# A change to a kernel

A Trainium2 kernel in raw Bass. Each change is traced through the code before it is run; then its result is given, and at the end why.

## The kernel

This version passes the check below. Parts that the changes do not touch are left out, as marked.

~~~python
from contextlib import ExitStack
import concourse.bass as bass
from concourse import mybir
F32 = mybir.dt.float32
F32R = mybir.dt.float32r
# ... lines 6 to 11 stand in the diff
P = 128
D = 256
KT = D // P
NB = 2
S = 1024
T = NB * S
NT = T // P
CH = 512
NCH = T // CH
M = 77
H = 16
# ... lines 23 to 25 left out
WIN = 64
WINQ = P + WIN
# ... lines 28 to 38 left out
def sems(nc, names):
    return named(**{n: nc.alloc_semaphore(f"{n}_{tag()}") for n in names.split()})
def sbuf(nc, st, name, shape, dt=F32):
    return st.enter_context(nc.sbuf_tensor(f"{name}_{tag()}", shape, dt))
def psum(nc, st, name, shape, dt=F32):
    return st.enter_context(nc.psum_tensor(f"{name}_{tag()}", shape, dt))
def over(ap, n):
    return ap.unsqueeze(1).broadcast_to([ap.shape[0], n, ap.shape[1]])
def last(ap, n):
    return ap.unsqueeze(2).broadcast_to([ap.shape[0], ap.shape[1], n])
def setup(nc, env, dram):
    with ExitStack() as st:
        s = sems(nc, "loaded cleared shaped")
        block = st.enter_context(nc.Block())
        @block.sync
        def _(sp):
            sp.dma_start(env.xT[:, :, :], dram.xT.rearrange("(k p) t -> p k t", p=P)).then_inc(s.loaded, 16)
            sp.dma_start(env.ctxT[:, :, :], dram.ctxT.rearrange("(k p) t -> p k t", p=P)).then_inc(s.loaded, 16)
            sp.wait_ge(s.loaded, 32)
        @block.gpsimd
        def _(pool):
            tiles = (env.ident, env.identb, env.causal_qk, env.causal_kq, env.window_qk, env.window_kq)
            for t in tiles:
                pool.memset(t[:, :], 0.0).then_inc(s.cleared, 1)
# ... lines 63 to 69 stand in the diff
            pool.affine_select(out=env.causal_qk[:, :], in_=env.causal_qk[:, :], compare_op=ALU.is_ge, fill=MASKED,
                               base=0, pattern=[[-1, P]], channel_multiplier=1).then_inc(s.shaped, 1)
            pool.affine_select(out=env.causal_kq[:, :], in_=env.causal_kq[:, :], compare_op=ALU.is_ge, fill=MASKED,
                               base=0, pattern=[[1, P]], channel_multiplier=-1).then_inc(s.shaped, 1)
            pool.affine_select(out=env.window_qk[:, :], in_=env.window_qk[:, :], compare_op=ALU.is_ge, fill=MASKED,
# ... lines 75 to 81 stand in the diff
                               base=WIN - 1, pattern=[[-1, WINQ]], channel_multiplier=1).then_inc(s.shaped, 1)
def residual_norm(nc, env, branch_matmuls=None, branch=None, bias=None):
    TC = CH // P
    with ExitStack() as st:
        s = sems(nc, "y_ready summed mean_ready centred squared var_ready rooted inverted spread rstd_ready normed")
        y_ps = psum(nc, st, "y_ps", [P, 2, KT, CH])
        mean_ps = psum(nc, st, "mean_ps", [P, CH])
        var_ps = psum(nc, st, "var_ps", [P, 2, TC])
        rstd_ps = psum(nc, st, "rstd_ps", [P, 2, CH])
        dev = sbuf(nc, st, "dev", [P, NCH, KT, CH])
        sq = sbuf(nc, st, "sq", [P, 2, KT, CH])
        std = sbuf(nc, st, "std", [P, NCH, TC])
        rstd = sbuf(nc, st, "rstd", [P, NCH, TC])
        diag = sbuf(nc, st, "diag", [P, 2, TC, P])
        block = st.enter_context(nc.Block())
        @block.tensor
        def _(pe):
            for n in range(NCH + 3):
# ... lines 100 to 112 left out
                if 2 <= n <= NCH + 1:
                    m = n - 2
                    pe.wait_ge(s.squared, m + 1)
                    if m >= 1:
                        pe.wait_ge(s.rooted, m)
# ... lines 118 to 122 left out
                if n >= 3:
                    m = n - 3
                    pe.wait_ge(s.spread, m + 1)
                    if m >= 2:
                        pe.wait_ge(s.normed, m - 1)
# ... lines 128 to 132 left out
        def _(act):
            for n in range(NCH):
                act.wait_ge(s.centred, n + 1)
                if n >= 2:
                    act.wait_ge(s.var_ready, n - 1)
                act.activation(sq[:, n % 2], dev[:, n], ACT.Square).then_inc(s.squared, 1)
                act.wait_ge(s.var_ready, n + 1)
                act.activation(std[:, n, :], var_ps[:, n % 2, :], ACT.Sqrt, bias=env.eps[:, 0:1]).then_inc(s.rooted, 1)
        @block.vector
        def _(dve):
            for n in range(NCH + 3):
                if n < NCH:
# ... lines 145 to 150 left out
                    if bias is None:
                        dve.tensor_tensor(x, y, x, ALU.add).then_inc(s.summed, 1)
                    else:
                        for k in range(KT):
                            add = dve.scalar_tensor_tensor(out=x[:, k], in0=y[:, k], scalar=bias[:, k:k + 1],
                                                           in1=x[:, k], op0=ALU.add, op1=ALU.add)
                        add.then_inc(s.summed, 1)
                if 1 <= n <= NCH:
                    m = n - 1
                    dve.wait_ge(s.mean_ready, m + 1)
                    dve.tensor_tensor(dev[:, m], env.xT[:, :, m * CH:(m + 1) * CH], over(mean_ps[:, :], KT),
                                      ALU.subtract).then_inc(s.centred, 1)
                if 2 <= n <= NCH + 1:
                    m = n - 2
                    dve.wait_ge(s.rooted, m + 1)
                    dve.reciprocal(rstd[:, m, :], std[:, m, :]).then_inc(s.inverted, 1)
# ... lines 167 to 171 left out
                if n >= 3:
                    m = n - 3
                    dve.wait_ge(s.rstd_ready, m + 1)
                    dve.tensor_tensor(env.xT[:, :, m * CH:(m + 1) * CH], dev[:, m], over(rstd_ps[:, m % 2, :], KT),
                                      ALU.mult).then_inc(s.normed, 1)
FF = 1024
NS = 10
def butterfly_stage(eng, y, tmp, coef, stride, step, n0):
# ... lines 180 to 183 left out
    for i in range(2):
        eng.tensor_tensor(pairs(tmp, i), pairs(y, 1 - i), pairs(par, i), ALU.mult).then_inc(step, 1)
    eng.wait_ge(step, n0 + 2)
    eng.tensor_tensor(y, y, own, ALU.mult).then_inc(step, 1)
    eng.wait_ge(step, n0 + 3)
    eng.tensor_tensor(y, y, tmp, ALU.add).then_inc(step, 1)
    eng.wait_ge(step, n0 + 4)
    return n0 + 4
def down_stages(nc, dram, down, first, n):
    s = sems(nc, "down_loaded coef_d0 coef_d1 d_step")
# ... lines 194 to 201 left out
    def run(pool):
        if first == 0:
            pool.wait_ge(s.down_loaded, 16)
        done = 0
        for i in range(n):
            pool.wait_ge(coef_ready[i % 2], 16 * (i // 2 + 1))
            done = butterfly_stage(pool, down.w[:, :, :], down.tmp[:, :, :], down.coef[:, i % 2], 2 ** (NS - 1 - first - i),
                                   s.d_step, done)
    return load, run
def min_gru(nc, env, dram, beside):
    with ExitStack() as st:
# ... lines 213 to 223 left out
        hid = sbuf(nc, st, "hid", [P, 2, S])
# ... lines 225 to 227 left out
            def _(sp):
                for n in "fih":
                    sp.dma_start(w[n][:, :], dram["w_" + n]).then_inc(s.loaded, 16)
                beside[0](sp)
            @block.gpsimd
            def _(pool):
                beside[1](pool)
# ... lines 235 to 305 left out
        residual_norm(nc, env, branch=h_out)
def wide_cross(nc, env, dram, beside):
    scale = float(32 ** -0.5)
    NK = NB * M
    HT = NT // NB
# ... lines 311 to 317 left out
        keep = sbuf(nc, st, "keep", [M, 1])
# ... lines 319 to 321 left out
        sc = sbuf(nc, st, "sc", [P, HT, M])
        rowmax = sbuf(nc, st, "rowmax", [P, NB, HT])
# ... lines 324 to 337 left out
            def _(sp):
                sp.dma_start(wkT[:, :, :], dram.wkT.rearrange("(k p) n -> p k n", p=P)).then_inc(s.loaded, 16)
                sp.dma_start(wq[:, :, :], dram.wq.rearrange("(k p) n -> p k n", p=P)).then_inc(s.loaded, 16)
                sp.dma_start(wvT[:, :, :], dram.wvT.rearrange("(k p) n -> p k n", p=P)).then_inc(s.loaded, 16)
                sp.dma_start(projT[:, :, :], dram.projT.rearrange("(k p) n -> p k n", p=P)).then_inc(s.loaded, 16)
                sp.dma_start(proj_b[:, :], dram.proj_b).then_inc(s.loaded, 16)
                sp.dma_start(mask_i[:, :], dram.mask.rearrange("(m a) -> m a", a=1)).then_inc(s.loaded, 16)
                beside[0](sp)
            @block.gpsimd
            def _(pool):
                beside[1](pool)
# ... lines 349 to 393 left out
            def _(act):
                for b in range(NB):
                    act.wait_ge(s.sub_done, b + 1)
                    act.activation(pr[:, b], sc[:, :, :], ACT.Exp, scale=scale).then_inc(s.exp_done, 1)
                for i in range(NT):
                    act.wait_ge(s.out_ready, i + 1)
                    act.activation(o[:, i, :], out_ps[:, i % 2, 0:D], ACT.Copy).then_inc(s.out_kept, 1)
# ... lines 401 to 439 left out
        residual_norm(nc, env, branch_matmuls=proj, bias=proj_b)
def butterfly_ffn(nc, env, dram, down):
    F = FF
    NF = F // P
# ... lines 444 to 478 left out
            def _(act):
                act.activation(x_hi[:, :, :], env.xT[:, :, :], ACT.Copy).then_inc(s.x_hi_done, 1)
                act.wait_ge(s.con_ready, 1)
                act.activation(con_hi[:, :, :], con_ps[:, :, :], ACT.Copy).then_inc(s.con_hi_done, 1)
                act.wait_ge(s.u_step, 4 * NS)
                act.activation(up_hi[:, :, :], up_w[:, :, :], ACT.Copy).then_inc(s.up_hi_done, 1)
# ... lines 485 to 502 left out
            def _(pool):
                pool.wait_ge(s.row_loaded, 16)
                n = 0
                for i in range(NS):
                    pool.wait_ge(coef_ready[i % 3], 16 * (i // 3 + 1))
                    n = butterfly_stage(pool, brow[:, :].unsqueeze(1), tmp_b[:, :].unsqueeze(1), coef_u[0:1, i % 3], 2 ** i, s.b_step, n)
            @block.tensor
            def _(pe):
                for f in range(NF):
                    for k in range(KT):
                        mm = pe.transpose(con_ps[:, f, k * P:(k + 1) * P], down.w[:, k, f * P:(f + 1) * P], env.ident[:, :])
                mm.then_inc(s.con_ready, 1)
                pe.wait_ge(s.b_step, 4 * NS)
                for f in range(NF):
                    mm = pe.matmul(bias_ps[:, f:f + 1], brow[:, f * P:(f + 1) * P], env.ident[0:1, 0:1], start=True, stop=True)
                mm.then_inc(s.bias_ready, 1)
# ... lines 519 to 552 left out
            def _(act):
                for i in range(NCH * NF):
                    n, f = i // NF, i % NF
                    act.wait_ge(s.hid_ready, i + 1)
                    if i >= 4:
                        act.wait_ge(s.lo_done, i - 3)
                    act.activation(lift[:, i % 4, :], hid_ps[:, i % 4, :], ACT.Gelu, bias=up_b[:, f:f + 1])\
                       .then_inc(s.gelu_done, 1)
# ... lines 561 to 575 left out
        residual_norm(nc, env, branch=y, bias=y_bias)
# ... lines 577 to 583 left out
        tiles = [(j, max(lo, j * P), min(hi, j * P + WINQ)) for j in range(S // P)]
# ... lines 585 to 589 left out
        if kind in ("full", "causal"):
# ... lines 591 to 598 left out
def attention(nc, env, dram, kind, scale, mask=None):
# ... lines 600 to 769 left out
                def turn(gu):
                    g = gu * per_unit + len(pieces)
                    pe.wait_ge(s.max_done, g - MAXB + 1)
                    pe.wait_ge(s.neg_ready, gu + 1)
                    pe.transpose(max_ps[0:HU * S // P, g % MAXB, 0:P], negc[:, :], env.ident[:, :]).then_inc(s.max_ready, 1)
# ... lines 775 to 974 left out
        residual_norm(nc, env, branch_matmuls=project, bias=bo)
# ... lines 976 to 980 left out
        s = sems(nc, "loaded")
        block = inner.enter_context(nc.Block())
        @block.sync
        def _(sp):
            for b in range(NB):
                sp.dma_start(raw_qk[:, b], m_qk(b)).then_inc(s.loaded, 16)
                sp.dma_start(raw_kq[:, b], m_kq(b)).then_inc(s.loaded, 16)
        @block.vector
        def _(dve):
            dve.wait_ge(s.loaded, 64)
            for b in range(NB):
                dve.tensor_scalar(t.qk[:, b], raw_qk[:, b], 0, value, op, ALU.mult)
                dve.tensor_scalar(t.kq[:, b], raw_kq[:, b].broadcast_to([M, S]), 0, value, op, ALU.mult)
    return t
def moe(nc, env, dram, E, F, topk, glu, score, shared, per=1):
    NF = per * F // P
# ... lines 997 to 1000 left out
    biased = "b1" in dram
    NW = 2 if glu else 1
    NWE = NW * KT * per * F + NF * D
    R = 2 if glu else 4
    with ExitStack() as st:
        y = sbuf(nc, st, "y", [P, KT, T])
        y_bias = sbuf(nc, st, "y_bias", [P, KT])
        with ExitStack() as inner:
# ... lines 1009 to 1042 left out
            def up_w(w, slot, a, kk, f):
                at = (a * KT + kk) * per * F + f * P
                return w[:, slot, at:at + P]
            def down_w(w, slot, f, m):
                at = NW * KT * per * F + f * D + m * P
                return w[:, slot, at:at + P]
# ... lines 1049 to 1059 left out
            def _(sp):
# ... lines 1061 to 1070 left out
                for c in range(T // CT):
                    def turn(k, e, slot, uses):
# ... lines 1073 to 1091 left out
            def _(pool):
# ... lines 1093 to 1098 left out
                pool.affine_select(out=before[:, :, :], in_=before[:, :, :], compare_op=ALU.is_gt, fill=0.0, base=0,
                                   pattern=[[1, E], [-1, E]], channel_multiplier=0).then_inc(s.before_ready, 1)
                pool.wait_ge(s.before_ready, 1)
                for c in range(T // CT):
                    def turn(k, e, slot, uses):
                        pool.wait_ge(w_ready[slot], uses * (16 * (NW + 1)))
                        pool.wait_ge(s.y_done, k * HV)
                        pool.tensor_tensor(w_hi[:, slot, :], raw[:, slot, :], env.ones[:, 0:1].broadcast_to([P, NWE]),
                                           ALU.mult).then_inc(s.w_hi_done, 1)
                        pool.wait_ge(s.w_hi_done, k + 1)
                        pool.tensor_tensor(w_lo[:, slot, :], raw[:, slot, :], w_hi[:, slot, :].bitcast(F32), ALU.subtract)\
                            .then_inc(s.w_split, 1)
                        pool.wait_ge(s.w_split, k + 3)
                    turns(pool, c * NG, turn)
            @block.tensor
            def _(pe):
# ... lines 1115 to 1126 left out
                for c in range(T // CT):
# ... lines 1128 to 1138 left out
                    def down(k, slot, half, opens, closes):
                        pe.wait_ge(s.mul_done, (k * HV + half) * NF + (NF + 4))
                        for m in range(KT):
                            for f in range(NF):
                                for i, (w, h) in enumerate(((w_hi, hid_hi), (w_hi, hid_lo), (w_lo, hid_hi))):
                                    mm = pe.matmul(y_ps[:, half, m, :], down_w(w, slot, f, m), h[:, half, f, :],
                                                   start=(opens and f == 0 and i == 0), stop=(closes and f == NF - 1 and i == 2),
                                                   skip_group_check=True)
# ... lines 1147 to 1149 left out
                    if "b2" in dram:
                        for half in range(HV):
                            for m in range(KT):
                                pe.matmul(y_ps[:, half, m, :], b2[:, m * P:(m + 1) * P],
                                          gT[:, c * CT + half * CH:c * CT + (half + 1) * CH], start=True, stop=False,
                                          skip_group_check=True)
# ... lines 1156 to 1158 left out
                    def turn(k, e, slot, uses):
                        pe.wait_ge(s.w_split, k + 3)
                        hidden(k, slot, 0)
                        if not first[0]:
                            down(k - 1, 1 - slot, 1, opens_with and first_down[0], False)
                            first_down[0] = False
                        hidden(k, slot, 1)
                        down(k, slot, 0, opens_with and first[0], False)
                        first[0] = False
# ... lines 1168 to 1171 left out
            def _(act):
                for k in range(KT):
                    act.activation(x_hi[:, k, :], env.xT[:, k, :], ACT.Copy).then_inc(s.x_hi_ready, 1)
                act.wait_ge(s.chain, 3 if score == "softmax" else 1)
                act.activation(sc[:, :, :], sc[:, :, :], ACT.Exp if score == "softmax" else ACT.Sigmoid).then_inc(s.acted, 1)
                for c in range(T // CT):
                    def turn(k, e, slot, uses):
                        if biased:
                            act.wait_ge(g_ready[slot], uses * (16 * 2))
                        for half in range(HV):
                            for f in range(NF):
                                n = (k * HV + half) * NF + f
                                act.wait_ge(s.hid_ready, n + 1)
                                act.wait_ge(s.mul_done, n + 1)
                                ins = hid_ps[:, bank(slot, half, f, R), 0, :]
                                out = lift[:, bank(slot, half, f, 4), :]
                                if glu:
                                    act.activation(out, ins, ACT.Silu).then_inc(s.act_ready, 1)
                                else:
                                    act.activation(out, ins, ACT.Gelu, bias=b1[:, slot, f:f + 1]).then_inc(s.act_ready, 1)
                    turns(act, c * NG, turn)
            @block.vector
            def _(dve):
                done = [0]
                def link(ins):
                    done[0] += 1
                    ins.then_inc(s.chain, 1)
                    dve.wait_ge(s.chain, done[0])
                dve.wait_ge(s.loaded, 16 * loads)
# ... lines 1201 to 1208 left out
                for k in range(KT):
                    dve.wait_ge(s.x_hi_ready, k + 1)
                    dve.tensor_tensor(x_lo[:, k, :], env.xT[:, k, :], x_hi[:, k, :].bitcast(F32), ALU.subtract).then_inc(s.x_lo_ready, 1)
                dve.wait_ge(s.acted, 1)
# ... lines 1213 to 1227 left out
                dve.tensor_tensor(sc[:, :, :], sc[:, :, :], last(total[:, :], E), ALU.mult).then_inc(s.gate_ready, 1)
                dve.wait_ge(s.turned, 1)
                dve.tensor_copy(gT[:, :], gT_ps).then_inc(s.kept, 1)
                for c in range(T // CT):
                    def turn(k, e, slot, uses):
                        dve.wait_ge(g_ready[slot], uses * (16 * (1 + biased)))
                        for half in range(HV):
                            dve.wait_ge(s.y_done, k * HV + (half + 1))
                            for f in range(NF):
                                n = (k * HV + half) * NF + f
                                dve.wait_ge(s.act_ready, n + (1 if glu else R + 1))
                                up = lift[:, bank(slot, half, f, 4), :]
                                if glu:
                                    dve.tensor_tensor(up, up, hid_ps[:, bank(slot, half, f, R), 1, :], ALU.mult).then_inc(s.hid_free, 1)
                                    dve.wait_ge(s.hid_free, n + (R + 1))
                                dve.tensor_tensor(up, up, gate[:, slot, f * per // NF, half * CH:(half + 1) * CH], ALU.mult).then_inc(s.gated, 1)
                                dve.wait_ge(s.gated, n + 1)
                                dve.tensor_copy(hid_hi[:, half, f, :], up).then_inc(s.hid_hi_done, 1)
                                dve.wait_ge(s.hid_hi_done, n + 1)
                                dve.tensor_tensor(hid_lo[:, half, f, :], up, hid_hi[:, half, f, :].bitcast(F32), ALU.subtract)\
                                   .then_inc(s.mul_done, 1)
                    turns(dve, c * NG, turn)
                    dve.wait_ge(s.y_done, (c + 1) * NG * HV + 2)
                    for half in range(HV):
# ... lines 1252 to 1257 stand in the diff
    def space(prefix):
# ... lines 1259 to 1268 stand in the diff
        setup(nc, env, space("in_"))
        def pad_attention():
            def pad_mask(b):
                return d["pad_mask"][b].unsqueeze(0).unsqueeze(0).broadcast_to([P, S // P, M])
            with ExitStack() as ms:
                t = mask_tiles(nc, ms, env, pad_mask, lambda b: d["pad_mask"][b].unsqueeze(1), 1, U8,
                               ALU.not_equal, MASKED, "pad")
                attention(nc, env, group("L2x_"), "xmask", float(8 ** -0.5), t)
        def masked_attention():
            with ExitStack() as ms:
                t = mask_tiles(nc, ms, env, lambda b: d["mask_qk"][b].rearrange("(t p) m -> p t m", p=P),
                               lambda b: d["mask_kq"][b], S, I32, ALU.is_equal, NEG, "seen")
                attention(nc, env, group("L3x_"), "xmask", float(HD ** -0.5), t)
        def layer0():
            with ExitStack() as ws:
                down = named(w=sbuf(nc, ws, "down_w", [P, KT, FF]), tmp=sbuf(nc, ws, "down_tmp", [P, KT, FF]),
                             coef=sbuf(nc, ws, "down_coef", [P, 2, 2, FF]))
                weights = group("L0f_")
                min_gru(nc, env, group("L0a_"), down_stages(nc, weights, down, 0, NS // 2))
                wide_cross(nc, env, space("L0x_"), down_stages(nc, weights, down, NS // 2, NS - NS // 2))
                butterfly_ffn(nc, env, space("L0f_"), down)
        plan = [
# ... lines 1291 to 1303 stand in the diff
                stage()
        with nc.Block() as block:
            @block.sync
            def _(sp):
                sp.dma_start(out.rearrange("(k p) t -> p k t", p=P), env.xT[:, :, :]).then_inc(stored, 16)
                sp.wait_ge(stored, 16)
def layouts(i):
    import numpy as np
    c = np.ascontiguousarray
    a = {n: np.asarray(x) for n, x in i.items()}
    r = {}
    def columns(b):
        return c(np.swapaxes(b.reshape(*b.shape[:-1], -1, P), -1, -2))
# ... lines 1317 to 1356 left out
    for n in ("q", "k"):
        w, bias = a["L2_xattn_W" + n], a["L2_xattn_b" + n]
        big, bb = np.zeros((D, H, HD), w.dtype), np.zeros((H, HD), bias.dtype)
        hq = w.shape[1] // (H // 2)
        big[:, :, :hq] = np.repeat(w.reshape(D, H // 2, hq), 2, 1)
        bb[:, :hq] = np.repeat(bias.reshape(H // 2, hq), 2, 0)
        r["L2x_W" + n], r["L2x_b" + n] = big.reshape(D, D), columns(bb.reshape(D))
    r["L2x_Wv"] = np.eye(D, dtype=np.float32)
    r["L2x_Wo"] = paired_rows(np.eye(D, dtype=np.float32))
    def grouped(shared, experts, per, rows):
        w = np.concatenate([shared[None], experts])
# ... lines 1368 to 1376 stand in the diff
        r["L2f_" + n] = grouped(a["L2_ffn_" + sm].reshape(a["L2_ffn_" + m].shape[1:]), a["L2_ffn_" + m], 3, rows)
# ... lines 1378 to 1386 stand in the diff
    import concourse.bacc as bacc
    from concourse.bass_utils import run_bass_kernel_spmd
    nc = bacc.Bacc("TRN2", target_bir_lowering=False, num_devices=1)
    arrays, aps = {}, {}
# ... lines 1391 to 1398 stand in the diff
    decoder(nc, aps, out)
    r = run_bass_kernel_spmd(nc, [arrays], core_ids=[0])
    return np.ascontiguousarray(r.results[0]["out_dram"].T).reshape(NB, S, D)
~~~

## The check

Each version is built for the chip and then run in the instruction-level simulator with its race detector on. The run must end, and the outputs must be finite and agree with the reference within bounds. A version can fail by a data race, a semaphore race, a deadlock, NaN or inf, wrong values, a read of memory that it has not written, or a refusal by the build. The simulator fills memory that was never written with NaN and refuses most reads of bytes that still belong to an earlier tile.

## Change 1, to the kernel above

~~~diff
--- before.py
+++ after.py
@@ -6,6 +6,7 @@
 BF16 = mybir.dt.bfloat16
 I32 = mybir.dt.int32
 U8 = mybir.dt.uint8
+U32 = mybir.dt.uint32
 ALU = mybir.AluOpType
 ACT = mybir.ActivationFunctionType
 AX = mybir.AxisListType
@@ -63,7 +64,10 @@
             pool.memset(env.avg[:, :], 1.0 / D).then_inc(s.cleared, 1)
             pool.memset(env.eps[:, :], EPS).then_inc(s.cleared, 1)
             pool.memset(env.ones[:, :], 1.0).then_inc(s.cleared, 1)
-            pool.wait_ge(s.cleared, len(tiles) + 3)
+            pool.memset(env.after[:, :], -1.0).then_inc(s.cleared, 1)
+            pool.wait_ge(s.cleared, len(tiles) + 4)
+            pool.affine_select(out=env.after[:, :], in_=env.after[:, :], compare_op=ALU.is_ge, fill=0.0, base=0,
+                               pattern=[[-1, P]], channel_multiplier=1).then_inc(s.shaped, 1)
             for t in (env.ident, env.identb):
                 pool.affine_select(out=t[:, :], in_=t[:, :], compare_op=ALU.not_equal, fill=1.0, base=0,
                                    pattern=[[-1, P]], channel_multiplier=1).then_inc(s.shaped, 1)
@@ -75,7 +79,7 @@
                                base=-1, pattern=[[1, WINQ]], channel_multiplier=-1).then_inc(s.shaped, 1)
             pool.affine_select(out=env.window_kq[:, :], in_=env.window_kq[:, :], compare_op=ALU.is_ge, fill=MASKED,
                                base=0, pattern=[[1, WINQ]], channel_multiplier=-1).then_inc(s.shaped, 1)
-            pool.wait_ge(s.shaped, 6)
+            pool.wait_ge(s.shaped, 7)
             pool.affine_select(out=env.window_qk[:, :], in_=env.window_qk[:, :], compare_op=ALU.is_ge, fill=MASKED,
                                base=WIN, pattern=[[-1, WINQ]], channel_multiplier=1).then_inc(s.shaped, 1)
             pool.affine_select(out=env.window_kq[:, :], in_=env.window_kq[:, :], compare_op=ALU.is_ge, fill=MASKED,
@@ -1252,6 +1256,382 @@
                         at = c * CT + half * CH
                         dve.tensor_copy(y[:, :, at:at + CH], y_ps[:, half]).then_inc(s.chunk_done, 1)
         residual_norm(nc, env, branch=y, bias=y_bias if "bs2" in dram else None)
+def routed_moe(nc, env, dram, E, K, F, glu, shared):
+    NF = F // P
+    NW = 2 if glu else 1
+    TB = P
+    NBLK = (T * K + E * (TB - 1)) // TB
+    NWE = NW * KT * F + NF * D
+    biased = not glu
+    ROW = NWE + (NF if biased else 0)
+    WB = 4
+    XB = 4
+    TE = NT * E
+    GT = 4
+    XO = E
+    with ExitStack() as st:
+        xl = sbuf(nc, st, "xl", [P, NT, 2 * E + D])
+        z = sbuf(nc, st, "z", [P, NT, D])
+        wi = sbuf(nc, st, "wi", [P, KT, P + E])
+        rb = sbuf(nc, st, "rb", [P, E])
+        b2 = sbuf(nc, st, "b2", [E, D])
+        sc = sbuf(nc, st, "sc", [P, NT, E])
+        rowmax = sbuf(nc, st, "rowmax", [P, NT])
+        top = sbuf(nc, st, "top", [P, NT, 8])
+        topi = sbuf(nc, st, "topi", [P, NT, 8], U32)
+        total = sbuf(nc, st, "total", [P, NT])
+        g = sbuf(nc, st, "g", [P, NT, K])
+        idf = sbuf(nc, st, "idf", [P, NT, K])
+        eq = sbuf(nc, st, "eq", [P, NT, K, E])
+        prod = sbuf(nc, st, "prod", [P, NT, K, E])
+        sel = sbuf(nc, st, "sel", [P, E, NT])
+        fresh = sbuf(nc, st, "fresh", [P, E, NT])
+        upto = sbuf(nc, st, "upto", [P, E, NT])
+        cnt_i = sbuf(nc, st, "cnt_i", [P, E], I32)
+        cnt = sbuf(nc, st, "cnt", [P, E])
+        end = sbuf(nc, st, "end", [P, E])
+        begin = sbuf(nc, st, "begin", [P, E])
+        slot_f = sbuf(nc, st, "slot_f", [P, NT, K])
+        slot = sbuf(nc, st, "slot", [P, NT, K], U32)
+        e_id = sbuf(nc, st, "e_id", [P, E])
+        blk = sbuf(nc, st, "blk", [1, NBLK])
+        past = sbuf(nc, st, "past", [1, NBLK, E])
+        owner_f = sbuf(nc, st, "owner_f", [1, NBLK])
+        owner = sbuf(nc, st, "owner", [1, NBLK], I32)
+        dense = sbuf(nc, st, "dense", [P, NT, E])
+        gT = sbuf(nc, st, "gT", [E, T])
+        w = sbuf(nc, st, "w", [P, WB, ROW])
+        xb = sbuf(nc, st, "xb", [P, XB, D])
+        xbT = sbuf(nc, st, "xbT", [P, 2, KT, TB])
+        act = sbuf(nc, st, "act", [P, 2, NF, CH if shared else TB])
+        hid = sbuf(nc, st, "hid", [P, 2, NF, CH if shared else TB])
+        yb = sbuf(nc, st, "yb", [P, 4, D])
+        yg = sbuf(nc, st, "yg", [P, NT, K, D])
+        sw = sbuf(nc, st, "sw", [P, NWE if shared else 1])
+        stat = sbuf(nc, st, "stat", [P, NT, 6])
+        mv = sbuf(nc, st, "mv", [P, NT, 2])
+        std = sbuf(nc, st, "std", [P, NT])
+        rstd = sbuf(nc, st, "rstd", [P, NT])
+        xn = xl[:, :, XO:XO + D]
+        A = psum(nc, st, "A", [P, 4, CH])
+        B = psum(nc, st, "B", [P, 2, CH])
+        C = psum(nc, st, "C", [P, 2, CH])
+        s = sems(nc, "loaded shared_loaded filled wi_ready turned xl_kept chain acted sel_ready ranked slots_ready owner_ready "
+                     "dense_ready gT_ready gT_kept z_ready z_added "
+                     "s_up s_act s_hid scattered w0 w1 w2 w3 x0 x1 x2 x3 t_ready t_kept up_ready act_ready "
+                     "hid_ready down_done y_kept stored0 stored1 stored2 stored3 got0 got1 got2 got3 "
+                     "mixed measured rooted normed spun kept")
+        w_ready = (s.w0, s.w1, s.w2, s.w3)
+        x_ready = (s.x0, s.x1, s.x2, s.x3)
+        stored = (s.stored0, s.stored1, s.stored2, s.stored3)
+        got = (s.got0, s.got1, s.got2, s.got3)
+        loads = 1 + biased * 2
+        xs, ys = env.xs_dram, env.ys_dram
+        block = st.enter_context(nc.Block())
+        def up_w(src, a, k, f):
+            at = (a * KT + k) * F + f * P
+            return src[:, at:at + P]
+        def down_w(src, f):
+            at = NW * KT * F + f * D
+            return src[:, at:at + D]
+        @block.sync
+        def _(sp):
+            sp.dma_start(wi[:, 0, 0:E], dram["Wr"][:, 0]).then_inc(s.loaded, 16)
+            sp.dma_start(wi[:, 1, P:P + E], dram["Wr"][:, 1]).then_inc(s.loaded, 16)
+            if biased:
+                sp.dma_start(rb[:, :], dram["router_b"].partition_broadcast(P)).then_inc(s.loaded, 16)
+                sp.dma_start(b2[:, :], dram["b2"]).then_inc(s.loaded, 16)
+            if shared:
+                sp.dma_start(sw[:, :], dram["S"]).then_inc(s.shared_loaded, 16)
+            sp.wait_ge(s.owner_ready, 1)
+            for j in range(NBLK):
+                e = sp.value_load(owner[0:1, j:j + 1], min_val=0, max_val=E - 1)
+                if j >= WB:
+                    sp.wait_ge(s.down_done, j - WB + 1)
+                sp.dma_start(w[:, j % WB, :], dram["W"][e]).then_inc(w_ready[j % WB], 16)
+                if j == 0:
+                    sp.wait_ge(s.scattered, 16 * NT * K)
+                if j >= XB:
+                    sp.wait_ge(s.t_ready, j - XB + 1)
+                sp.dma_start(xb[:, j % XB, :], xs[j * TB:(j + 1) * TB, :]).then_inc(x_ready[j % XB], 16)
+        @block.gpsimd
+        def _(pool):
+            pool.iota(e_id[:, :], [[1, E]], base=0, channel_multiplier=0, allow_small_or_imprecise_dtypes=True).then_inc(s.filled, 1)
+            pool.iota(blk[:, :], [[TB, NBLK]], base=0, channel_multiplier=0, allow_small_or_imprecise_dtypes=True).then_inc(s.filled, 1)
+            pool.memset(fresh[:, :, :], 1.0).then_inc(s.filled, 1)
+            pool.wait_ge(s.filled, 3)
+            pool.memset(fresh[:, :, 0:1], 0.0).then_inc(s.filled, 1)
+            pool.wait_ge(s.slots_ready, 1)
+            for t in range(NT):
+                for k in range(K):
+                    pool.indirect_dma_start(out=xs[:, :], out_offset=bass.IndirectOffsetOnAxis(ap=slot[:, t, k:k + 1], axis=0),
+                                            in_=xl[:, t, XO:XO + D], in_offset=None).then_inc(s.scattered, 16)
+            for j in range(NBLK):
+                pool.wait_ge(s.y_kept, j + 1)
+                pool.dma_start(ys[j * TB:(j + 1) * TB, :], yb[:, j % 4, :]).then_inc(stored[j % 4], 16)
+            for r in range(4):
+                pool.wait_ge(stored[r], 16 * len(range(r, NBLK, 4)))
+            for t in range(NT):
+                for k in range(K):
+                    pool.indirect_dma_start(out=yg[:, t, k, :], out_offset=None, in_=ys[:, :],
+                                            in_offset=bass.IndirectOffsetOnAxis(ap=slot[:, t, k:k + 1], axis=0)).then_inc(got[t // GT], 16)
+        @block.tensor
+        def _(pe):
+            pe.wait_ge(s.loaded, 16 * (2 + 2 * biased))
+            pe.wait_ge(s.wi_ready, 2)
+            for t in range(NT):
+                if t >= 2:
+                    pe.wait_ge(s.xl_kept, t - 1)
+                for k in range(KT):
+                    mm = pe.matmul(B[:, t % 2, k * (P + E):(k + 1) * (P + E)], env.xT[:, k, t * P:(t + 1) * P], wi[:, k, :],
+                                   start=True, stop=True, skip_group_check=True)
+                mm.then_inc(s.turned, 1)
+            pe.wait_ge(s.sel_ready, 1)
+            flat = sel[:, :, :].rearrange("p e t -> p (e t)")
+            pe.matmul(C[:, 0, 0:TE], env.ones[:, :], flat, start=True, stop=True)
+            pe.matmul(C[:, 1, 0:TE], env.after[:, :], flat, start=True, stop=True).then_inc(s.ranked, 1)
+            if biased:
+                pe.wait_ge(s.dense_ready, 1)
+                for t in range(NT):
+                    mm = pe.transpose(A[0:E, t // 4, t % 4 * P:(t % 4 + 1) * P], dense[:, t, :], env.ident[:, :])
+                mm.then_inc(s.gT_ready, 1)
+                pe.wait_ge(s.gT_kept, 1)
+                for t in range(NT):
+                    if t >= 2:
+                        pe.wait_ge(s.z_added, t - 1)
+                    pe.matmul(C[:, t % 2, 0:D], gT[:, t * P:(t + 1) * P], b2[:, :], start=True, stop=True).then_inc(s.z_ready, 1)
+            if shared:
+                pe.wait_ge(s.shared_loaded, 16)
+                for c in range(NCH + 1):
+                    if c < NCH:
+                        for f in range(NF):
+                            n = c * NF + f
+                            if n >= 2:
+                                pe.wait_ge(s.s_hid, n - 1)
+                            for a in range(NW):
+                                for k in range(KT):
+                                    mm = pe.matmul(A[:, n % 2 * 2 + a, :], up_w(sw, a, k, f), env.xT[:, k, c * CH:(c + 1) * CH],
+                                                   start=(k == 0), stop=(k == KT - 1))
+                            mm.then_inc(s.s_up, 1)
+                    if c:
+                        pe.wait_ge(s.s_hid, c * NF)
+                        if c == 1:
+                            pe.wait_ge(s.slots_ready, 1)
+                        for i in range(CH // P):
+                            t = (c - 1) * (CH // P) + i
+                            if t >= 2:
+                                pe.wait_ge(s.z_added, t - 1)
+                            for f in range(NF):
+                                mm = pe.matmul(C[:, t % 2, 0:D], hid[:, (c - 1) % 2, f, i * P:(i + 1) * P], down_w(sw, f),
+                                               start=(f == 0), stop=(f == NF - 1))
+                            mm.then_inc(s.z_ready, 1)
+            def spin(j):
+                pe.wait_ge(x_ready[j % XB], 16 * (j // XB + 1))
+                if j >= 2:
+                    pe.wait_ge(s.t_kept, j - 1)
+                for k in range(KT):
+                    mm = pe.transpose(B[:, j % 2, k * TB:(k + 1) * TB], xb[:, j % XB, k * P:(k + 1) * P], env.ident[:, :])
+                mm.then_inc(s.t_ready, 1)
+            def lift(j):
+                pe.wait_ge(w_ready[j % WB], 16 * (j // WB + 1))
+                pe.wait_ge(s.t_kept, j + 1)
+                if j >= 2:
+                    pe.wait_ge(s.hid_ready, j - 1)
+                elif shared:
+                    pe.wait_ge(s.s_hid, NCH * NF)
+                else:
+                    pe.wait_ge(s.gT_kept, 1)
+                for a in range(NW):
+                    for f in range(NF):
+                        for k in range(KT):
+                            mm = pe.matmul(A[:, j % 2 * 2 + a, f * TB:(f + 1) * TB], up_w(w[:, j % WB], a, k, f), xbT[:, j % 2, k, :],
+                                           start=(k == 0), stop=(k == KT - 1), skip_group_check=True)
+                mm.then_inc(s.up_ready, 1)
+            def drop(j):
+                pe.wait_ge(s.hid_ready, j + 1)
+                if j >= 2:
+                    pe.wait_ge(s.y_kept, j - 1)
+                else:
+                    pe.wait_ge(s.z_added, NT)
+                for f in range(NF):
+                    mm = pe.matmul(C[:, j % 2, 0:D], hid[:, j % 2, f, 0:TB], down_w(w[:, j % WB], f),
+                                   start=(f == 0), stop=(f == NF - 1))
+                mm.then_inc(s.down_done, 1)
+            spin(0)
+            for j in range(NBLK):
+                if j + 1 < NBLK:
+                    spin(j + 1)
+                lift(j)
+                if j:
+                    drop(j - 1)
+            drop(NBLK - 1)
+            pe.wait_ge(s.t_kept, NBLK)
+            for t in range(NT):
+                pe.wait_ge(s.normed, t + 1)
+                if t >= 2:
+                    pe.wait_ge(s.kept, t - 1)
+                for k in range(KT):
+                    mm = pe.transpose(B[:, t % 2, k * P:(k + 1) * P], xn[:, t, k * P:(k + 1) * P], env.ident[:, :])
+                mm.then_inc(s.spun, 1)
+        @block.scalar
+        def _(act_e):
+            for t in range(NT):
+                act_e.wait_ge(s.turned, t + 1)
+                act_e.activation(xl[:, t, :], B[:, t % 2, 0:2 * (P + E)], ACT.Copy).then_inc(s.xl_kept, 1)
+            act_e.wait_ge(s.chain, 3 + biased)
+            act_e.activation(sc[:, :, :], sc[:, :, :], ACT.Exp).then_inc(s.acted, 1)
+            if shared:
+                for n in range(NCH * NF):
+                    c, f = n // NF, n % NF
+                    act_e.wait_ge(s.s_up, n + 1)
+                    if c >= 2 and f == 0:
+                        act_e.wait_ge(s.z_ready, (c - 1) * (CH // P))
+                    act_e.activation(act[:, c % 2, f, :], A[:, n % 2 * 2, :], ACT.Silu).then_inc(s.s_act, 1)
+            def turn(j):
+                act_e.wait_ge(s.t_ready, j + 1)
+                if j >= 2:
+                    act_e.wait_ge(s.up_ready, j - 1)
+                act_e.activation(xbT[:, j % 2].rearrange("p k n -> p (k n)"), B[:, j % 2, 0:D], ACT.Copy).then_inc(s.t_kept, 1)
+            def keep(t0):
+                for t in range(t0, t0 + GT):
+                    act_e.wait_ge(s.spun, t + 1)
+                    act_e.activation(env.xT[:, :, t * P:(t + 1) * P], B[:, t % 2, 0:D].rearrange("p (k n) -> p k n", k=KT), ACT.Copy)\
+                         .then_inc(s.kept, 1)
+            turn(0)
+            for j in range(NBLK):
+                if j + 1 < NBLK:
+                    turn(j + 1)
+                act_e.wait_ge(s.up_ready, j + 1)
+                if glu:
+                    if j >= 2:
+                        act_e.wait_ge(s.hid_ready, j - 1)
+                    else:
+                        act_e.wait_ge(s.s_hid, NCH * NF)
+                    act_e.activation(act[:, j % 2, :, 0:TB], A[:, j % 2 * 2, :].rearrange("p (f n) -> p f n", f=NF), ACT.Silu).then_inc(s.act_ready, 1)
+                else:
+                    if j >= 2:
+                        act_e.wait_ge(s.down_done, j - 1)
+                    for f in range(NF):
+                        a = act_e.activation(hid[:, j % 2, f, 0:TB], A[:, j % 2 * 2, f * TB:(f + 1) * TB], ACT.Gelu,
+                                             bias=w[:, j % WB, NWE + f:NWE + f + 1])
+                    a.then_inc(s.hid_ready, 1)
+            for t in range(0, NT, GT):
+                act_e.wait_ge(s.measured, t + GT)
+                act_e.activation(std[:, t:t + GT], mv[:, t:t + GT, 1], ACT.Sqrt, bias=env.eps[:, 0:1]).then_inc(s.rooted, 1)
+                if t:
+                    keep(t - GT)
+            keep(NT - GT)
+        @block.vector
+        def _(dve):
+            done = [0]
+            def link(ins):
+                done[0] += 1
+                ins.then_inc(s.chain, 1)
+                dve.wait_ge(s.chain, done[0])
+            dve.tensor_copy(wi[:, 0, E:], env.ident[:, :]).then_inc(s.wi_ready, 1)
+            dve.tensor_copy(wi[:, 1, 0:P], env.ident[:, :]).then_inc(s.wi_ready, 1)
+            dve.wait_ge(s.loaded, 16 * (2 + 2 * biased))
+            dve.wait_ge(s.filled, 4)
+            dve.wait_ge(s.xl_kept, NT)
+            link(dve.tensor_tensor(sc[:, :, :], xl[:, :, 0:E], xl[:, :, E + D:], ALU.add))
+            if biased:
+                link(dve.tensor_tensor(sc[:, :, :], sc[:, :, :], over(rb[:, :], NT), ALU.add))
+            link(dve.tensor_reduce(rowmax[:, :], sc[:, :, :], AX.X, ALU.max))
+            link(dve.tensor_tensor(sc[:, :, :], sc[:, :, :], last(rowmax[:, :], E), ALU.subtract))
+            dve.wait_ge(s.acted, 1)
+            for t in range(NT):
+                ins = dve.max(top[:, t, :], sc[:, t, :])
+                done[0] += 1
+                ins.then_inc(s.chain, 1)
+            dve.wait_ge(s.chain, done[0])
+            for t in range(NT):
+                ins = dve.max_index(topi[:, t, :], top[:, t, :], sc[:, t, :])
+                done[0] += 1
+                ins.then_inc(s.chain, 1)
+            dve.wait_ge(s.chain, done[0])
+            link(dve.tensor_copy(idf[:, :, :], topi[:, :, 0:K]))
+            link(dve.tensor_tensor(eq[:, :, :, :], idf[:, :, :].unsqueeze(3).broadcast_to([P, NT, K, E]),
+                                   e_id[:, :].unsqueeze(1).unsqueeze(1).broadcast_to([P, NT, K, E]), ALU.is_equal))
+            dve.tensor_reduce(sel[:, :, :].rearrange("p e t -> p t e"), eq[:, :, :, :].rearrange("p t k e -> p t e k"),
+                              AX.X, ALU.add).then_inc(s.sel_ready, 1)
+            link(dve.tensor_reduce(total[:, :], top[:, :, 0:K], AX.X, ALU.add))
+            link(dve.reciprocal(total[:, :], total[:, :]))
+            link(dve.tensor_tensor(g[:, :, :], top[:, :, 0:K], last(total[:, :], K), ALU.mult))
+            dve.wait_ge(s.ranked, 1)
+            link(dve.tensor_tensor_scan(upto[:, :, :].rearrange("p e t -> p (e t)"), fresh[:, :, :].rearrange("p e t -> p (e t)"),
+                                        C[:, 0, 0:TE], 0.0, ALU.mult, ALU.add))
+            link(dve.tensor_scalar(cnt_i[:, :], upto[:, :, NT - 1], float(TB - 1), None, ALU.add))
+            link(dve.tensor_scalar(cnt_i[:, :], cnt_i[:, :], -TB, None, ALU.bitwise_and))
+            link(dve.tensor_copy(cnt[:, :], cnt_i[:, :]))
+            link(dve.tensor_tensor_scan(end[:, :], env.ones[:, 0:E], cnt[:, :], 0.0, ALU.mult, ALU.add))
+            link(dve.tensor_tensor(begin[:, :], end[:, :], cnt[:, :], ALU.subtract))
+            link(dve.tensor_tensor(upto[:, :, :], upto[:, :, :], C[:, 1, 0:TE].rearrange("p (e t) -> p e t", e=E), ALU.add))
+            link(dve.tensor_tensor(upto[:, :, :], upto[:, :, :], last(begin[:, :], NT), ALU.add))
+            link(dve.tensor_tensor(prod[:, :, :, :], eq[:, :, :, :],
+                                   upto[:, :, :].rearrange("p e t -> p t e").unsqueeze(2).broadcast_to([P, NT, K, E]), ALU.mult))
+            link(dve.tensor_reduce(slot_f[:, :, :], prod[:, :, :, :], AX.X, ALU.add))
+            dve.tensor_copy(slot[:, :, :], slot_f[:, :, :]).then_inc(s.slots_ready, 1)
+            link(dve.tensor_tensor(past[:, :, :], end[0:1, :].unsqueeze(1).broadcast_to([1, NBLK, E]),
+                                   blk[:, :].unsqueeze(2).broadcast_to([1, NBLK, E]), ALU.is_le))
+            link(dve.tensor_reduce(owner_f[:, :], past[:, :, :], AX.X, ALU.add))
+            dve.tensor_scalar(owner[:, :], owner_f[:, :], float(E - 1), None, ALU.min).then_inc(s.owner_ready, 1)
+            if biased:
+                link(dve.tensor_tensor(prod[:, :, :, :], eq[:, :, :, :], g[:, :, :].unsqueeze(3).broadcast_to([P, NT, K, E]), ALU.mult))
+                dve.tensor_reduce(dense[:, :, :], prod[:, :, :, :].rearrange("p t k e -> p t e k"), AX.X, ALU.add).then_inc(s.dense_ready, 1)
+                dve.wait_ge(s.gT_ready, 1)
+                dve.tensor_copy(gT[:, :], A[0:E].rearrange("e a n -> e (a n)")).then_inc(s.gT_kept, 1)
+            def settle(t):
+                dve.wait_ge(s.z_ready, t + 1)
+                dve.tensor_tensor(z[:, t, :], C[:, t % 2, 0:D], xl[:, t, XO:XO + D], ALU.add).then_inc(s.z_added, 1)
+            if shared:
+                for c in range(NCH + 1):
+                    for f in range(NF if c < NCH else 0):
+                        n = c * NF + f
+                        dve.wait_ge(s.s_act, n + 1)
+                        if c >= 2 and f == 0:
+                            dve.wait_ge(s.z_ready, (c - 1) * (CH // P))
+                        dve.tensor_tensor(hid[:, c % 2, f, :], act[:, c % 2, f, :], A[:, n % 2 * 2 + 1, :], ALU.mult).then_inc(s.s_hid, 1)
+                    for i in range(CH // P if c else 0):
+                        settle((c - 1) * (CH // P) + i)
+            else:
+                for t in range(NT):
+                    settle(t)
+            def hold(j):
+                dve.wait_ge(s.down_done, j + 1)
+                if j >= 4:
+                    dve.wait_ge(stored[j % 4], 16 * (j // 4))
+                dve.tensor_copy(yb[:, j % 4, :], C[:, j % 2, 0:D]).then_inc(s.y_kept, 1)
+            for j in range(NBLK):
+                if glu:
+                    dve.wait_ge(s.act_ready, j + 1)
+                    if j >= 2:
+                        dve.wait_ge(s.down_done, j - 1)
+                    dve.tensor_tensor(hid[:, j % 2, :, 0:TB], act[:, j % 2, :, 0:TB],
+                                      A[:, j % 2 * 2 + 1, :].rearrange("p (f n) -> p f n", f=NF), ALU.mult).then_inc(s.hid_ready, 1)
+                if j:
+                    hold(j - 1)
+            hold(NBLK - 1)
+            def normalise(t0):
+                dve.wait_ge(s.rooted, t0 // GT + 1)
+                link(dve.reciprocal(rstd[:, t0:t0 + GT], std[:, t0:t0 + GT]))
+                for t in range(t0, t0 + GT):
+                    dve.tensor_scalar(xn[:, t, :], z[:, t, :], mv[:, t, 0:1], rstd[:, t:t + 1], ALU.subtract, ALU.mult).then_inc(s.normed, 1)
+            mixed = 0
+            for t0 in range(0, NT, GT):
+                dve.wait_ge(got[t0 // GT], 16 * GT * K)
+                for k in range(K):
+                    for t in range(t0, t0 + GT):
+                        dve.scalar_tensor_tensor(out=z[:, t, :], in0=yg[:, t, k, :], scalar=g[:, t, k:k + 1], in1=z[:, t, :],
+                                                 op0=ALU.mult, op1=ALU.add).then_inc(s.mixed, 1)
+                    mixed += GT
+                    dve.wait_ge(s.mixed, mixed)
+                for t in range(t0, t0 + GT):
+                    link(dve.bn_stats(stat[:, t, :], z[:, t, :]))
+                for t in range(t0, t0 + GT):
+                    dve.bn_aggr(mv[:, t, :], stat[:, t, :]).then_inc(s.measured, 1)
+                if t0:
+                    normalise(t0 - GT)
+            normalise(NT - GT)
 def decoder(nc, d, out, stages=STAGES):
     def group(prefix):
         return {n[len(prefix):]: a for n, a in d.items() if n.startswith(prefix)}
@@ -1259,10 +1639,10 @@
         return named(**group(prefix))
     with ExitStack() as st:
         env = named(
-            q_dram=d["q_dram"], k_dram=d["k_dram"],
+            q_dram=d["q_dram"], k_dram=d["k_dram"], xs_dram=d["xs_dram"], ys_dram=d["ys_dram"],
             xT=sbuf(nc, st, "xT", [P, KT, T]), ctxT=sbuf(nc, st, "ctxT", [P, KT, NB * M]),
             ident=sbuf(nc, st, "ident", [P, P]), identb=sbuf(nc, st, "identb", [P, P], BF16),
-            avg=sbuf(nc, st, "avg", [P, P]), eps=sbuf(nc, st, "eps", [P, 1]), ones=sbuf(nc, st, "ones", [P, P]),
+            avg=sbuf(nc, st, "avg", [P, P]), eps=sbuf(nc, st, "eps", [P, 1]), ones=sbuf(nc, st, "ones", [P, P]), after=sbuf(nc, st, "after", [P, P]),
             causal_qk=sbuf(nc, st, "causal_qk", [P, P], BF16), causal_kq=sbuf(nc, st, "causal_kq", [P, P], BF16),
             window_qk=sbuf(nc, st, "window_qk", [P, WINQ], BF16), window_kq=sbuf(nc, st, "window_kq", [P, WINQ], BF16))
         stored = st.enter_context(nc.semaphore("stored"))
@@ -1291,13 +1671,13 @@
             layer0,
             lambda: attention(nc, env, group("L1a_"), "causal", float(HD ** -0.5)),
             lambda: attention(nc, env, group("L1x_"), "xcausal", float(HD ** -0.5)),
-            lambda: moe(nc, env, group("L1f_"), 8, 512, 2, True, "softmax", 1),
+            lambda: routed_moe(nc, env, group("L1f_"), 8, 2, 512, True, True),
             lambda: attention(nc, env, group("L2a_"), "full", float(D ** -0.5)),
             pad_attention,
             lambda: moe(nc, env, group("L2f_"), 8, 128, 2, False, "sigmoid", 1, per=3),
             lambda: attention(nc, env, group("L3a_"), "window", float(HD ** -0.5)),
             masked_attention,
-            lambda: moe(nc, env, group("L3f_"), 16, 512, 4, False, "softmax", 0),
+            lambda: routed_moe(nc, env, group("L3f_"), 16, 4, 512, False, False),
         ]
         for stage in plan[:stages] if isinstance(stages, int) else [plan[i] for i in stages]:
             with nc.cleanup_on_exit():
@@ -1368,9 +1748,11 @@
         w = w.reshape(-1, per, *w.shape[1:])
         w = w if rows else w.swapaxes(1, 2)
         return c(w.reshape(w.shape[0], -1, w.shape[-1]) if rows else w.reshape(*w.shape[:2], -1))
-    r["L1f_Wr"] = a["L1_ffn_Wr"]
-    for n, m, sm in (("W1", "Wg", "Sg"), ("Wu", "Wu", "Su"), ("W2", "Wd", "Sd")):
-        r["L1f_" + n] = grouped(a["L1_ffn_" + sm].reshape(a["L1_ffn_" + m].shape[1:]), a["L1_ffn_" + m], 1, True)
+    def lanes(w):
+        return w.reshape(*w.shape[:-2], -1, P, w.shape[-1]).swapaxes(-2, -3).reshape(*w.shape[:-2], P, -1)
+    r["L1f_Wr"] = c(a["L1_ffn_Wr"].reshape(KT, P, -1).swapaxes(0, 1))
+    r["L1f_W"] = c(np.concatenate([lanes(a["L1_ffn_" + n]) for n in ("Wg", "Wu", "Wd")], -1))
+    r["L1f_S"] = c(np.concatenate([lanes(a["L1_ffn_" + n]) for n in ("Sg", "Su", "Sd")], -1))
     for n, m in (("Wr", "gate_W"), ("b2", "b2")):
         r["L2f_" + n] = a["L2_ffn_" + m]
     for n, m, sm, rows in (("W1", "W1", "Ws1", False), ("W2", "W2", "Ws2", True)):
@@ -1378,9 +1760,9 @@
     r["L2f_bs2"] = columns(a["L2_ffn_bs2"])
     r["L2f_b1"] = columns(np.concatenate([a["L2_ffn_bs1"].reshape(1, -1), a["L2_ffn_b1"]]).reshape(3, -1))
     r["L2f_route_scale"] = a["L2_ffn_route_scale"].reshape(1)
-    for n, m in (("Wr", "router_w"), ("router_b", "router_b"), ("W1", "w1"), ("W2", "w2"), ("b2", "b2")):
-        r["L3f_" + n] = c(a["L3_ffn_" + m])
-    r["L3f_b1"] = columns(a["L3_ffn_b1"])
+    r["L3f_Wr"] = c(a["L3_ffn_router_w"].reshape(KT, P, -1).swapaxes(0, 1))
+    r["L3f_W"] = c(np.concatenate([lanes(a["L3_ffn_w1"]), lanes(a["L3_ffn_w2"]), columns(a["L3_ffn_b1"])], -1))
+    r["L3f_router_b"], r["L3f_b2"] = a["L3_ffn_router_b"], a["L3_ffn_b2"]
     return r
 def kernel(**inputs):
     import numpy as np
@@ -1391,8 +1773,9 @@
     for name, a in layouts(inputs).items():
         arrays[name + "_dram"] = a
         aps[name] = nc.dram_tensor(name + "_dram", a.shape, mybir.dt.from_np(a.dtype), kind="ExternalInput").ap()
-    for p, e in (("L1f_", 9), ("L2f_", 9), ("L3f_", 16)):
-        aps[p + "gates"] = nc.dram_tensor(p + "gates_dram", [e, T], F32, kind="Internal").ap()
+    aps["L2f_gates"] = nc.dram_tensor("L2f_gates_dram", [9, T], F32, kind="Internal").ap()
+    for n in ("xs", "ys"):
+        aps[n + "_dram"] = nc.dram_tensor(n + "_rows_dram", [79 * P, D], F32, kind="Internal").ap()
     for n in "qk":
         aps[n + "_dram"] = nc.dram_tensor(n + "_parts_dram", [NB, 2, D, S], F32, kind="Internal").ap()
     out = nc.dram_tensor("out_dram", [D, T], F32, kind="ExternalOutput").ap()
~~~

### Trace

1. Hunks in order.
- The U32 dtype is added.
- `setup` fills a new `env.after` with a memset and an affine_select; the `cleared` bound rises by one and the `shaped` bound goes from 6 to 7.
- `routed_moe` is new: about 45 SBUF tensors, PSUM A (4 banks), B (2), C (2), some 50 semaphores, and DRAM rows `xs` and `ys`.
- `decoder` adds `xs_dram`, `ys_dram` and `after`, and the plan uses `routed_moe` for L1f (E=8, K=2, glu, shared) and L3f (E=16, K=4, biased).
- `layouts` packs W, S and Wr per partition. `kernel` declares Internal `xs`/`ys` of 79*128 rows of 256.

2. `setup`: six tiles plus avg, eps, ones and after make 10, equal to `len(tiles) + 4`. Selections before the second wait are after, ident, identb, causal_qk, causal_kq, window_qk and window_kq: 7. `after[p,i]` keeps -1 where p-i>=0, else 0. Closed.

3. Space for L1f, in bytes per partition. NWE=ROW=3072 and NBLK=5112//128=39.
- xl 17408, z 16384, wi 1088, rb 32, b2 1024: 35936.
- sc 512, rowmax 64, top 512, topi 512, total 64, g 128, idf 128, eq 1024, prod 1024, sel/fresh/upto 1536: 41440.
- four count tensors 128, slot_f and slot 256, e_id 32, blk 156, past 1248, owners 312, dense 512: 44084.
- gT 8192, w 49152, xb 4096, xbT 2048, act 16384, hid 16384, yb 4096, yg 32768, sw 12288: 189492.
- stat 384, mv 128, std and rstd 128: 190132.
- env: xT 16384, ctxT 1232, ident 512, identb 256, avg 512, eps 4, ones 512, after 512, causal 512, window 768: 21204.

The total is 211336, against about 208 KiB. It fits by about 1,400, small rounding included. L3f has w 32832 and yg 65536 but small act/hid and no sw, near 206000. PSUM is exactly 8 banks.

4. Projection. k=0 writes columns [E | x0], k=1 writes [x1 | E], so a row is E, 256, E, matching `xl` with XO=E. The router sum `xl[:, :, 0:E]` plus `xl[:, :, E + D:]` is right. For t=2 PE waits `xl_kept`>=1; for t=15, 14. `loaded` reaches 32 or 64, equal to `16 * (2 + 2 * biased)`. ACT's Exp waits chain 3 or 4, exactly the links before it. Closed.

5. Ranks. `ones` gives per-tile totals, the scan with `fresh`=0 at t=0 restarts per expert, and `after` subtracts tokens p>=m, leaving an exclusive rank. Counts round up by +127 and AND -128. DVE AND in raw-bit mode is exact on the 32-bit lane, per the Trainium skill's scalar operands page; the printed text does not show how the builder encodes the integer -128. `slot` = begin + rank is unique per (token, choice). L3f has (8192+2032)//128 = 79 blocks, matching the row allocation.

6. Could the C banks collide with the scan? Biased: PE waits `dense_ready` and `gT_kept`, both after DVE's C reads. Shared: `if c == 1: pe.wait_ge(s.slots_ready, 1)` precedes the first down write. Closed.

7. Shared loop: n=2 waits `s_hid`>=1 before reusing A banks 0,1; n=15 waits 14. At c=2 ACT waits `z_ready`>=4; PE reaches those downs after `s_hid` 4, and DVE settles t=0 after finishing c=1's eight hids. No cycle. The last `z_added` is 16.

8. Block pipeline. PE runs spin0, spin1, lift0, spin2 (`t_kept` 1), lift1, drop0, then spin3, lift2 (`hid_ready` 1), drop1. ACT runs turn0, turn1, act0, turn2 (`up_ready` 1). DVE runs hid0, hid1, hold0. At j=20 SP waits `down_done`>=17, so block 16 has released slot 0, and `t_ready`>=17 for xb. yb at j=4 waits `stored0` 16. The last drop is fed by the last hid; no cycle. B's first reuse is ordered through `owner_ready`, which follows DVE's `xl_kept` wait.

9. Who writes every row of xs before it is read? The only writers are `pool.indirect_dma_start(out=xs[:, :], ...)`, one row per slot. In L1f that is 16*2*128 = 4096 rows. SP then reads `xs[j * TB:(j + 1) * TB, :]` for j=0..38, which is 4992 rows. At least 896 are padding that no line writes: `xs_rows` is Internal and no memset or copy clears it. L1f runs before L3f, so no earlier stage filled them. The `scattered` wait orders the real rows but cannot supply these.

10. Where does the padding go? If unwritten memory holds NaN, `xb` gets NaN partitions. The transpose against `ident` follows. The Trainium skill's TensorE page describes a transpose as a matmul in transpose mode, `out = in.T @ identity`. Taken arithmetically, NaN times the identity's 0 is NaN and one padded token spoils its whole 128-token block, real tokens included. If it is pure movement, NaN stays in the padded columns: up matmuls keep tokens in columns, down gives one row per token, and the gather by `slot` never selects padding. Even then PE, ACT, DVE and yb carry NaN on the way. Nothing printed masks it.

11. Remaining places. The gather waits for all four `stored` totals; `got` reaches 16*4*K per group. z is accumulated with a wait after each k. `measured`, `rooted`, `normed`, `spun` and `kept` form a chain with one group of lag and no cycle. Weight packing agrees with `up_w` and `down_w`: k-major 512 columns, then f-major 256 columns, bias at NWE. The rank of the Sg/Su/Sd inputs is not printed; the removed lines reshaped them, and this is undecided. The scatters name disjoint rows.

12. Ranking: the certain fault on every schedule is that L1f reads at least 896 unwritten xs rows and feeds them to arithmetic. It is met at the first block containing padding. It could be reported as an unwritten read, but with NaN-filled memory the likely form is NaN on the way, possibly reaching the output through the transpose. The undecided risks are the `S` shape and the integer immediate. The forecast is NaN; a pass would require that NaN in padding stay tolerated.

Verdict before the run: it produces NaN or inf (chance of passing: 30 in 100).

### Result

The version produced NaN or inf.

~~~text
NonfiniteError: xs_rows_dram has 14592 nan elements, 44.53125%
~~~

## Trying a fix

Step 9 found this fault: `xs_rows_dram` has padding rows that no scatter writes. The 14592 NaN elements are 57 rows of 256, and 44.53125% of 32768, one 128-row block read. Both row buffers need finite bytes before any stage; `setup` has free SBUF for that.

~~~diff
--- before.py
+++ after.py
@@ -50,5 +50,6 @@
 def setup(nc, env, dram):
     with ExitStack() as st:
-        s = sems(nc, "loaded cleared shaped")
+        s = sems(nc, "loaded cleared shaped zeroed")
+        zero = sbuf(nc, st, "zero", [P, env.xs_dram.shape[0] // P, D])
         block = st.enter_context(nc.Block())
         @block.sync
@@ -56,7 +57,11 @@
             sp.dma_start(env.xT[:, :, :], dram.xT.rearrange("(k p) t -> p k t", p=P)).then_inc(s.loaded, 16)
             sp.dma_start(env.ctxT[:, :, :], dram.ctxT.rearrange("(k p) t -> p k t", p=P)).then_inc(s.loaded, 16)
-            sp.wait_ge(s.loaded, 32)
+            sp.wait_ge(s.zeroed, 1)
+            for rows in (env.xs_dram, env.ys_dram):
+                sp.dma_start(rows.rearrange("(n p) d -> p n d", p=P), zero[:, :, :]).then_inc(s.loaded, 16)
+            sp.wait_ge(s.loaded, 64)
         @block.gpsimd
         def _(pool):
+            pool.memset(zero[:, :, :], 0.0).then_inc(s.zeroed, 1)
             tiles = (env.ident, env.identb, env.causal_qk, env.causal_kq, env.window_qk, env.window_kq)
             for t in tiles:
~~~

Every row of both buffers is zero before `setup` ends, so padding reads are finite in L1f; L3f finds zeros or finite rows left by L1f. Filling `ys` also covers a gather judged by its whole source. Four DMAs give 64, matching the wait. The scratch takes 80896 bytes per partition beside 21204 and is released afterwards. The main risk is a second fault, in the gather, the final norm or L3f, that the stop hid. Chance of passing: 77 in 100.

The patched version passed the check.

The run confirms that the fill in `setup` cures the fault; the patched version was not run on a chip. "Both row buffers need finite bytes" is too strong: Pool stores all `NBLK` blocks of `ys`, and `slot` names no later row, so that fill is unproven. A fill of `xs` alone, ordered before the scatter, would also make the padding finite.

## Why change 1 failed

The deciding rule is the stated check: memory never written holds NaN. A wait orders writes but supplies no bytes. Before the change `moe` read its tokens from `env.xT`, which is written in full, and had no padded rows.

Chip harm is unclear. Stale DRAM need not be NaN, and no gathered slot names a padding row, but the padding shares a transpose with real rows.

The trace in hindsight. Step 9 decided the case.

Step 7 is false in "c=1's eight hids": with NF = 4, c=1 has four; eight is the count over c=0 and c=1. The absence of a cycle stands.

Step 10's spread through the transpose was a conditional guess; the message already reports the NaN in the DRAM rows, so the spread was not needed.

The patched version leaves the doubted `-TB` immediate and the packing of `S` as they were, and it passes, so simulator and build accept both. Step 3's margin is untouched, because the scratch tensor `zero` is released when `setup` ends.

To carry over. When a change scatters rows into an Internal DRAM buffer padded to whole blocks and then loads whole blocks, compare rows written with rows loaded, and look for a fill of the padding that is ordered before the load, and also before the scatter where it covers scattered rows.
